# Explicit PSUM slot assignment in a fused attention and feed-forward kernel, with a reordered maxima schedule and the causal select moved to GpSimd

A Trainium2 kernel in Tile, reviewed for correctness before it was run.

## The reference

~~~python
import numpy as np
import jax
import jax.numpy as jnp
def _softmax(x, axis=-1):
    return jax.nn.softmax(x, axis=axis)
def _gelu(x):
    return jax.nn.gelu(x, approximate=True)
def _silu(x):
    return jax.nn.silu(x)
def _sigmoid(x):
    return jax.nn.sigmoid(x)
def _layernorm(x, axis=-1, eps=1e-05):
    m = jnp.mean(x, axis=axis, keepdims=True)
    v = jnp.var(x, axis=axis, keepdims=True)
    return (x - m) / jnp.sqrt(v + eps)
def _scatter_add(tgt, idx, src, axis=0):
    return tgt.at[idx].add(src)
def _segment_sum(src, seg, n):
    return jax.ops.segment_sum(src, seg, n)
kernel_name = 'mk_sandwich_d1_jaxref_r2_dba93c'
def setup_inputs(seed: int=0):
    np.random.seed(seed)
    _w = jnp.asarray
    def _L0_attn_setup():
        import math
        import jax, jax.numpy as jnp
        import numpy as np
        B, S, D, H = (2, 1024, 512, 16)
        HD = D // H
        key = jax.random.key(seed)
        k1, k2, k3 = jax.random.split(key, 3)
        h = jax.random.normal(k1, (B, S, D), dtype=jnp.float32)
        Wqvk = jax.random.normal(k2, (D, 3 * D), dtype=jnp.float32) * (1.0 / math.sqrt(D))
        Wo = jax.random.normal(k3, (D, D), dtype=jnp.float32) * (1.0 / math.sqrt(D))
        return {'h': h, 'Wqvk': Wqvk, 'Wo': Wo}
    _L0_attn_in = _L0_attn_setup()
    def _L0_ffn_setup():
        import jax, jax.numpy as jnp
        import numpy as np
        B, S, D_MODEL, D_FF = (4, 1024, 512, 2048)
        def _quantum_transform(hidden, theta, w_real, w_imag):
            imag = w_imag * jnp.sin(theta + hidden * 0.1)
            quantum_phase = jnp.cos(theta) * w_real + jnp.sin(theta) * w_imag
            return hidden + quantum_phase * imag * 0.1
        key = jax.random.key(seed)
        ks = jax.random.split(key, 8)
        return {'x': jax.random.normal(ks[0], (B, S, D_MODEL), dtype=jnp.float32), 'W1': jax.random.normal(ks[1], (D_MODEL, D_FF), dtype=jnp.float32) * (1.0 / np.sqrt(D_MODEL)), 'b1': jnp.zeros((D_FF,), dtype=jnp.float32), 'quantum_phases': jax.random.normal(ks[2], (D_FF,), dtype=jnp.float32) * (2.0 * np.pi), 'quantum_weights_real': jax.random.normal(ks[3], (D_FF,), dtype=jnp.float32) * 0.1, 'quantum_weights_imag': jax.random.normal(ks[4], (D_FF,), dtype=jnp.float32) * 0.1, 'W2': jax.random.normal(ks[5], (D_FF, D_MODEL), dtype=jnp.float32) * (1.0 / np.sqrt(D_FF)), 'b2': jnp.zeros((D_MODEL,), dtype=jnp.float32)}
    _L0_ffn_in = _L0_ffn_setup()
    _d = {'L0_attn_h': _L0_attn_in['h'], 'L0_attn_Wqvk': _L0_attn_in['Wqvk'], 'L0_attn_Wo': _L0_attn_in['Wo'], 'L0_ffn_W1': _L0_ffn_in['W1'], 'L0_ffn_b1': _L0_ffn_in['b1'], 'L0_ffn_quantum_phases': _L0_ffn_in['quantum_phases'], 'L0_ffn_quantum_weights_real': _L0_ffn_in['quantum_weights_real'], 'L0_ffn_quantum_weights_imag': _L0_ffn_in['quantum_weights_imag'], 'L0_ffn_W2': _L0_ffn_in['W2'], 'L0_ffn_b2': _L0_ffn_in['b2']}
    _x0 = _d['L0_attn_h']
    _d['L0_attn_h'] = jax.random.normal(jax.random.fold_in(jax.random.key(seed), 1), (8, 1024, 512), dtype=_x0.dtype)
    del _x0
    return _d
def reference(L0_attn_h, L0_attn_Wqvk, L0_attn_Wo, L0_ffn_W1, L0_ffn_b1, L0_ffn_quantum_phases, L0_ffn_quantum_weights_real, L0_ffn_quantum_weights_imag, L0_ffn_W2, L0_ffn_b2):
    def _L0_attn_ref(h, Wqvk, Wo):
        import math
        import jax, jax.numpy as jnp
        import numpy as np
        B, S, D, H = (2, 1024, 512, 16)
        HD = D // H
        b, s, d = h.shape
        qvk = (h @ Wqvk).reshape(b, s, 3, H, HD)
        q, v, k = (qvk[:, :, 0], qvk[:, :, 1], qvk[:, :, 2])
        scores = jnp.einsum('bshi,bthi->bsth', q, k)
        mask = jnp.where(jnp.arange(s)[None, :] > jnp.arange(s)[:, None], jnp.float32(-jnp.inf), jnp.float32(0.0))
        scores = scores + mask[None, :, :, None]
        scores = scores / math.sqrt(d)
        weights = jax.nn.softmax(scores, axis=2)
        wv = jnp.einsum('bsth,bthi->bshi', weights, v).reshape(b, s, d)
        return wv @ Wo
    def _L0_ffn_ref(x, W1, b1, quantum_phases, quantum_weights_real, quantum_weights_imag, W2, b2):
        import jax, jax.numpy as jnp
        import numpy as np
        B, S, D_MODEL, D_FF = (4, 1024, 512, 2048)
        def _quantum_transform(hidden, theta, w_real, w_imag):
            imag = w_imag * jnp.sin(theta + hidden * 0.1)
            quantum_phase = jnp.cos(theta) * w_real + jnp.sin(theta) * w_imag
            return hidden + quantum_phase * imag * 0.1
        hidden = jnp.einsum('bsd,df->bsf', x, W1) + b1
        q = _quantum_transform(hidden, quantum_phases, quantum_weights_real, quantum_weights_imag)
        act = jax.nn.relu(q)
        return jnp.einsum('bsf,fd->bsd', act, W2) + b2
    x = L0_attn_h
    x = x + _layernorm(_L0_attn_ref(_layernorm(x, axis=-1), L0_attn_Wqvk, L0_attn_Wo), axis=-1)
    x = x + _layernorm(_L0_ffn_ref(_layernorm(x, axis=-1), L0_ffn_W1, L0_ffn_b1, L0_ffn_quantum_phases, L0_ffn_quantum_weights_real, L0_ffn_quantum_weights_imag, L0_ffn_W2, L0_ffn_b2), axis=-1)
    return x
_drawn_inputs = setup_inputs
def setup_inputs(seed=0):
    import zlib
    import numpy as np
    out = dict(_drawn_inputs(seed))
    spreads = {'L0_ffn_b1': (0.0, 0.1), 'L0_ffn_b2': (0.0, 0.1)}
    factors = {'L0_ffn_quantum_phases': 8.0,
     'L0_ffn_quantum_weights_real': 39.4,
     'L0_ffn_quantum_weights_imag': 8.0}
    for name, (base, spread) in spreads.items():
        noise = np.random.default_rng([zlib.crc32(name.encode()), seed]).standard_normal(out[name].shape)
        drawn = base * np.exp(spread * noise) if base else spread * noise
        out[name] = jnp.asarray(drawn.astype(out[name].dtype))
    for name, factor in factors.items():
        out[name] = (out[name] * factor).astype(out[name].dtype)
    return out
~~~

## The kernel before

This version passed the check below.

~~~python
import math
from contextlib import ExitStack
import numpy as np
import concourse.bass as bass
import concourse.tile as tile
from concourse import mybir
from concourse.masks import make_identity
from concourse._compat import with_exitstack
F32 = mybir.dt.float32
BF16 = mybir.dt.bfloat16
AF = mybir.ActivationFunctionType
ALU = mybir.AluOpType
P = 128
NH = 16
EPS = 1e-5
BIG = 3.0e38
FMAX = 3.4028234663852886e38
C1 = 6.28125
C2 = float(np.float32(2.0 * math.pi - C1))
INV2PI = float(np.float32(1.0 / (2.0 * math.pi)))
MAGIC = 12582912.0
PI_IN = float(np.nextafter(np.float32(math.pi), np.float32(0)))
@with_exitstack
def kernel_body(
    ctx: ExitStack,
    tc: tile.TileContext,
    x_in: bass.AP,
    w_qvk: bass.AP,
    w_o: bass.AP,
    w1: bass.AP,
    b1: bass.AP,
    theta: bass.AP,
    w_real: bass.AP,
    w_imag: bass.AP,
    w2: bass.AP,
    b2: bass.AP,
    out: bass.AP,
):
    nc = tc.nc
    B, S, D = x_in.shape
    FF = w1.shape[1]
    HD = D // NH
    KC = D // P
    NT = S // P
    NFC = FF // P
    HALF = 512
    TPB = HALF // P
    HPG = P // HD
    NG = NH // HPG
    QSCALE = 1.0 / math.sqrt(D)
    HC = HPG // 2
    MPART = 3
    const = ctx.enter_context(tc.tile_pool(name="const", bufs=1))
    xp = ctx.enter_context(tc.tile_pool(name="xp", bufs=8))
    tp = ctx.enter_context(tc.tile_pool(name="tp", bufs=4))
    qkp = ctx.enter_context(tc.tile_pool(name="qkp", bufs=2))
    vp = ctx.enter_context(tc.tile_pool(name="vp", bufs=2))
    pp = ctx.enter_context(tc.tile_pool(name="pp", bufs=5))
    tmp = ctx.enter_context(tc.tile_pool(name="tmp", bufs=5))
    small = ctx.enter_context(tc.tile_pool(name="small", bufs=4))
    ps = ctx.enter_context(tc.tile_pool(name="ps", bufs=4, space=bass.MemoryType.PSUM))
    def matmul(*args, **kwargs):
        tc.keep_in_program_order(nc.tensor.matmul(*args, **kwargs))
    def transpose_on_pe(*args):
        tc.keep_in_program_order(nc.tensor.transpose(*args))
    def psum(shape, name, dtype=F32):
        return ps.tile(shape, dtype, tag="s", name=name)
    xt = {}
    def load_x(b, t):
        xt[b, t] = xp.tile([P, D], F32, tag="x", name=f"x_{b}_{t}")
        nc.sync.dma_start(xt[b, t], x_in[b, t * P : (t + 1) * P, :])
    for t in range(NT):
        load_x(0, t)
    wqvk_sb = const.tile([P, KC, 3 * D], F32, tag="wqvk", name="wqvk_sb")
    wo_sb = const.tile([P, KC, D], F32, tag="wo", name="wo_sb")
    w1_sb = const.tile([P, KC, FF], F32, tag="w1", name="w1_sb")
    w2_sb = const.tile([P, NFC, D], F32, tag="w2", name="w2_sb")
    wqvk_v = w_qvk.rearrange("(kc p) n -> p kc n", p=P)
    for part in (0, 2, 1):
        nc.scalar.dma_start(
            wqvk_sb[:, :, part * D : (part + 1) * D], wqvk_v[:, :, part * D : (part + 1) * D]
        )
    ident = const.tile([P, P], F32, tag="ident", name="ident")
    make_identity(nc, ident)
    ident_h = const.tile([P, P], BF16, tag="ident_h", name="ident_h")
    nc.vector.tensor_copy(ident_h, ident)
    mask = const.tile([P, HALF], BF16, tag="mask", name="mask")
    nc.gpsimd.memset(mask, 0.0)
    nc.gpsimd.affine_select(
        out=mask[:, HALF - P :],
        in_=mask[:, HALF - P :],
        compare_op=ALU.is_ge,
        fill=-BIG,
        base=0,
        pattern=[[-1, P]],
        channel_multiplier=1,
    )
    seen = const.tile([P, P], BF16, tag="seen", name="seen")
    nc.gpsimd.memset(seen, BIG)
    nc.gpsimd.affine_select(
        out=seen,
        in_=seen,
        compare_op=ALU.is_ge,
        fill=0.0,
        base=0,
        pattern=[[1, P]],
        channel_multiplier=-1,
    )
    mhalf = const.tile([P, TPB], F32, tag="mhalf", name="mhalf")
    nc.gpsimd.memset(mhalf, -0.5)
    ones = const.tile([P, HD], F32, tag="ones", name="ones")
    nc.gpsimd.memset(ones, 1.0)
    minus1 = const.tile([P, P], BF16, tag="minus1", name="minus1")
    nc.gpsimd.memset(minus1, -1.0)
    parts_q = []
    for n in range(2):
        t = const.tile([P, TPB, P], BF16, tag=f"parts_q{n}", name=f"parts_q{n}")
        nc.gpsimd.memset(t, 0.0)
        parts_q.append(t)
    prm_in = tmp.tile([4 * NFC, P], F32, tag="tmp", name="prm_in")
    for n, a in enumerate((b1, theta, w_real, w_imag)):
        nc.sync.dma_start(prm_in[n * NFC : (n + 1) * NFC, :], a.rearrange("(c p) -> c p", p=P))
    b2_sb = const.tile([P, D], F32, tag="b2", name="b2_sb")
    nc.sync.dma_start(b2_sb, b2.partition_broadcast(P))
    nc.scalar.dma_start(wo_sb, w_o.rearrange("(kc p) n -> p kc n", p=P))
    nc.scalar.dma_start(w1_sb, w1.rearrange("(kc p) n -> p kc n", p=P))
    nc.scalar.dma_start(w2_sb, w2.rearrange("(fc p) n -> p fc n", p=P))
    prm = const.tile([P, 4 * NFC], F32, tag="prm", name="prm")
    coef = const.tile([P, NFC], F32, tag="coef", name="coef")
    def reduce_angle(r, k, u, turns):
        if turns:
            nc.vector.tensor_scalar(k, u, INV2PI, turns, ALU.mult, ALU.add)
            nc.vector.tensor_scalar(k, k, MAGIC, MAGIC, ALU.add, ALU.subtract)
        else:
            nc.vector.tensor_scalar(k, u, INV2PI, MAGIC, ALU.mult, ALU.add)
            nc.vector.tensor_scalar(k, k, MAGIC, None, ALU.subtract)
        nc.vector.scalar_tensor_tensor(r, k, -C1, u, ALU.mult, ALU.add)
        nc.vector.scalar_tensor_tensor(r, k, -C2, r, ALU.mult, ALU.add)
    def clamp(r):
        nc.vector.tensor_scalar(r, r, PI_IN, -PI_IN, ALU.min, ALU.max)
    def prepare_parameters():
        pt = psum([P, 4 * NFC], "prm_t")
        transpose_on_pe(pt, prm_in, ident[: 4 * NFC, : 4 * NFC])
        nc.vector.tensor_copy(prm, pt)
        th, wr, wi = (prm[:, n * NFC : (n + 1) * NFC] for n in (1, 2, 3))
        room = tmp.tile([P, 4, NFC], F32, tag="tmp", name="prm_room")
        sn, cs, kk, kc = (room[:, n, :] for n in range(4))
        reduce_angle(sn, kk, th, 0.0)
        clamp(sn)
        nc.scalar.activation(sn, sn, AF.Sin)
        reduce_angle(cs, kc, th, 0.25)
        nc.vector.tensor_scalar(cs, cs, math.pi / 2, None, ALU.add)
        clamp(cs)
        nc.scalar.activation(cs, cs, AF.Sin)
        nc.vector.tensor_mul(cs, cs, wr)
        nc.vector.tensor_mul(sn, sn, wi)
        nc.vector.tensor_add(cs, cs, sn)
        nc.vector.scalar_tensor_tensor(coef, cs, 0.1, wi, ALU.mult, ALU.mult)
    def moments(src, mv):
        st = small.tile([P, 6], F32, tag="st", name="st", bufs=4)
        nc.vector.bn_stats(st, src)
        nc.vector.bn_aggr(mv, st)
    def rstd_of(mv, n):
        rs = small.tile([P, n], F32, tag=f"rs{n}", name="rs")
        nc.gpsimd.tensor_scalar(rs, mv[:, :, 1], EPS, None, ALU.add)
        nc.gpsimd.tensor_tensor(rs, rs, mhalf[:, :n], ALU.pow)
        return rs
    def normalised(dst, src, mv, rs):
        nc.vector.tensor_scalar(dst, src, mv[:, 0, 0:1], rs, ALU.subtract, ALU.mult)
    def one_mv():
        return small.tile([P, 1, 2], F32, tag="mv1", name="mv1", bufs=6)
    def staged(n, *stages):
        for s in range(n + len(stages) - 1):
            for k in reversed(range(len(stages))):
                if 0 <= s - k < n:
                    stages[k](s - k)
            yield True
    def norm_stages(source, own, dst, evacuate):
        mvs, rss, xns = {}, {}, {}
        def measure(t):
            mvs[t] = one_mv()
            moments(source(t), mvs[t][:, 0, :])
            rss[t] = rstd_of(mvs[t], 1)
        def scale(t):
            xns[t] = source(t) if own else tmp.tile([P, D], F32, tag="tmp", name="xn")
            normalised(xns[t], source(t), mvs[t], rss[t])
        def transpose(t):
            pt = psum([P, KC, P], "xn_t")
            for kc in range(KC):
                transpose_on_pe(pt[:, kc, :], xns[t][:, kc * P : (kc + 1) * P], ident)
            evacuate(dst(t), pt)
        return measure, scale, transpose
    def residual_stages(target, y):
        mvs, rss = {}, {}
        def measure(t):
            mvs[t] = one_mv()
            moments(y(t), mvs[t][:, 0, :])
            rss[t] = rstd_of(mvs[t], 1)
        def add(t):
            normalised(y(t), y(t), mvs[t], rss[t])
            nc.vector.tensor_add(target(t), target(t), y(t))
        return measure, add
    def advance(work, steps=1):
        for _ in range(steps):
            if next(work, None) is None:
                return
    def finish(work):
        for _ in work:
            pass
    xnT, qk, v = {}, {}, {}
    def columns(halves, t):
        return halves[t // TPB][:, :, (t % TPB) * P : (t % TPB + 1) * P]
    def norm1(b, again):
        for half in range(2):
            xnT[b, half] = tp.tile([P, KC, HALF], F32, tag="t", name=f"xnT_{b}_{half}")
        xs = {}
        def load(t):
            xs[t] = tmp.tile([P, D], F32, tag="tmp", name="xin")
            nc.sync.dma_start(xs[t], x_in[b, t * P : (t + 1) * P, :])
        stages = norm_stages(
            lambda t: xs[t] if again else xt[b, t],
            again,
            lambda t: columns([xnT[b, 0], xnT[b, 1]], t),
            nc.vector.tensor_copy if again else nc.scalar.copy,
        )
        return staged(NT, *((load,) if again else ()), *stages)
    def project_qkv(b, g):
        qk[b, g] = qkp.tile([P, 2, S], F32, tag="qk", name=f"qk_{b}_{g}")
        v[b, g] = vp.tile([P, NT, P], F32, tag="v", name=f"v_{b}_{g}")
        for half in range(2):
            pq = psum([P, 2, HALF], "pq")
            for n, part in enumerate((0, 2)):
                c0 = part * D + g * P
                for kc in range(KC):
                    matmul(
                        pq[:, n, :],
                        wqvk_sb[:, kc, c0 : c0 + P],
                        xnT[b, half][:, kc, :],
                        start=(kc == 0),
                        stop=(kc == KC - 1),
                    )
                    if kc % 2:
                        yield True
            tok = slice(half * HALF, (half + 1) * HALF)
            nc.scalar.activation(qk[b, g][:, 0, tok], pq[:, 0, :], AF.Copy, scale=QSCALE)
            nc.scalar.copy(qk[b, g][:, 1, tok], pq[:, 1, :])
        pv = psum([P, NT, P], "pv")
        c0 = D + g * P
        for t in range(NT):
            for kc in range(KC):
                matmul(
                    pv[:, t, :],
                    xnT[b, t // TPB][:, kc, (t % TPB) * P : (t % TPB + 1) * P],
                    wqvk_sb[:, kc, c0 : c0 + P],
                    start=(kc == 0),
                    stop=(kc == KC - 1),
                )
            if t % 2:
                yield True
        nc.scalar.copy(v[b, g], pv)
    MAX_UNITS = (
        ((4, 0),), ((5, 0),), ((0, 0), (2, 0)), ((6, 0),), ((3, 0),),
        ((1, 0), (5, 1)), ((4, 1), (6, 1)), ((7, 0),), ((7, 1),),
    )
    MAX_FILL = (1, 1, 2, 1, 1, 2, 2, 2)
    KEY_UNITS = (
        ((0,), (1, 3), (2,)),
        ((0,), (1,), (2,), (3,), (4,), (5, 7), (6,)),
    )
    def find_maxima(b, g, work):
        t = qk[b, g]
        mxs = [
            small.tile([P, c + 1, TPB, HPG], F32, tag=f"mx{c}", name="mx", bufs=2)
            for c in range(2)
        ]
        def split(c):
            top = mxs[c][:, 0]
            if c:
                nc.vector.tensor_tensor(top, top, mxs[c][:, 1], ALU.max)
            parts = parts_q[c].rearrange("p i (j r) -> p i j r", r=HD)
            for r in range(MPART):
                nc.vector.tensor_copy(parts[:, :, :, r], top)
                if r < MPART - 1:
                    nc.vector.tensor_tensor(top, top, parts[:, :, :, r], ALU.subtract)
        def maxima(blocks):
            scs = [psum([P, 2, HALF], "sc") for _ in range(HC)]
            at = 0
            placed = []
            for i, kc in blocks:
                k0 = kc * HALF
                n = min(HALF, (i + 1) * P - k0)
                for j in range(HPG):
                    r = slice(j * HD, (j + 1) * HD)
                    matmul(
                        scs[j // 2][:, j % 2, at : at + n],
                        t[r, 0, i * P : (i + 1) * P],
                        t[r, 1, k0 : k0 + n],
                        start=True,
                        stop=True,
                    )
                placed.append((i, kc, slice(at, at + n), n))
                at += n
            for k, sc in enumerate(scs):
                for i, kc, cols, n in placed:
                    mx = mxs[i // TPB][:, kc, i % TPB, 2 * k : 2 * k + 2]
                    if kc < i // TPB:
                        nc.vector.tensor_reduce(
                            out=mx, in_=sc[:, :, cols], op=ALU.max, axis=mybir.AxisListType.X
                        )
                        continue
                    for m in range(2):
                        nc.vector.tensor_tensor_reduce(
                            out=sc[:, m, cols],
                            in0=sc[:, m, cols],
                            in1=mask[:, HALF - n :],
                            scale=1.0,
                            scalar=-FMAX,
                            op0=ALU.add,
                            op1=ALU.max,
                            accum_out=mx[:, m : m + 1],
                        )
        for unit, fill in enumerate(MAX_FILL):
            maxima(MAX_UNITS[unit])
            if unit == 5:
                split(0)
            if unit == 7:
                mT = transpose_maxima(parts_q[0], nc.scalar.copy)
                fill -= g == NG - 1
            advance(work, fill)
        def close():
            maxima(MAX_UNITS[-1])
            split(1)
        return mT, close
    def transpose_maxima(parts, evacuate):
        pt = psum([P, TPB, P], "parts_t", BF16)
        for n in range(TPB):
            transpose_on_pe(pt[:, n, :], parts[:, n, :], ident_h)
        mT = small.tile([P, HALF], BF16, tag="mT", name="mT", bufs=2)
        evacuate(mT, pt.rearrange("p n t -> p (n t)"))
        return mT
    def weigh(b, g, c, keys, mT):
        t = qk[b, g]
        sts = [psum([P, 2, HALF], "st") for _ in range(HC)]
        at = 0
        placed, own = [], []
        for kb in keys:
            q0 = max(c * HALF, kb * P)
            n = (c + 1) * HALF - q0
            cols = slice(at, at + n)
            for j in range(HPG):
                r = slice(j * HD, (j + 1) * HD)
                matmul(
                    sts[j // 2][:, j % 2, cols],
                    minus1[r, :],
                    mT[r, HALF - n :],
                    start=True,
                    stop=False,
                )
            for j in range(HPG):
                r = slice(j * HD, (j + 1) * HD)
                matmul(
                    sts[j // 2][:, j % 2, cols],
                    t[r, 1, kb * P : (kb + 1) * P],
                    t[r, 0, q0 : q0 + n],
                    start=False,
                    stop=True,
                )
            if kb >= c * TPB:
                own.append(at)
            placed.append((kb, cols, n))
            at += n
        width, weights = at, []
        for st in sts:
            w = pp.tile([P, 2, HALF], F32, tag="p", name="w")
            nc.scalar.activation(w[:, :, :width], st[:, :, :width], AF.Exp)
            for at in own:
                square = w[:, :, at : at + P]
                nc.vector.tensor_tensor(
                    square, square, seen.unsqueeze(1).to_broadcast([P, 2, P]), ALU.min
                )
            weights.append(w)
        return weights, placed
    def weighted_values(acc, b, g, first, last, weights, placed):
        for part in range(2):
            for k, (kb, cols, n) in enumerate(placed):
                for j in range(HPG):
                    r = slice(j * HD, (j + 1) * HD)
                    matmul(
                        acc[r, part, HALF - n :],
                        ones if part else v[b, g][:, kb, r],
                        weights[j // 2][:, j % 2, cols],
                        start=first and k == 0,
                        stop=last and k == len(placed) - 1,
                    )
    def normalise(acc, dst):
        sums = tmp.tile([P, HALF], F32, tag="tmp", name="sums")
        nc.vector.transpose(sums, acc[:, 1, :])
        nc.scalar.copy(dst, acc[:, 0, :])
        yield True
        rinv = small.tile([P, HALF // HD], F32, tag="rinv", name="rinv", bufs=2)
        nc.vector.reciprocal(rinv, sums.rearrange("p (n r) -> p n r", r=HD)[:, :, 0])
        nc.vector.transpose(
            sums.rearrange("p (n r) -> p n r", r=HD),
            rinv.unsqueeze(2).to_broadcast([P, HALF // HD, HD]),
        )
        nc.vector.tensor_tensor(dst, dst, sums, ALU.mult)
        yield True
    def attention(b, wvT, after):
        late = [None]
        def flush():
            if late[0] is not None:
                late[0]()
                late[0] = None
        def projections(g):
            if g + 1 < NG:
                return project_qkv(b, g + 1)
            if g + 1 == NG and b + 1 < B:
                return project_qkv(b + 1, 0)
            return iter(())
        rests = []
        def settle():
            while rests:
                finish(rests.pop(0))
        work = projections(0)
        for g in range(NG):
            mT, close = find_maxima(b, g, work)
            mTs = [mT]
            more, first = after(g)
            at = 0
            for c in range(2):
                acc = None
                units = KEY_UNITS[c]
                for u, keys in enumerate(units):
                    weights, placed = weigh(b, g, c, keys, mTs[c])
                    if at == 0:
                        close()
                    flush()
                    if at > 1:
                        settle()
                    if at == 2:
                        mTs.append(transpose_maxima(parts_q[1], nc.vector.tensor_copy))
                    if acc is None:
                        acc = psum([P, 2, HALF], "acc")
                    def step(acc=acc, u=u, last=u == len(units) - 1, weights=weights,
                             placed=placed, c=c, g=g):
                        weighted_values(acc, b, g, u == 0, last, weights, placed)
                        if last:
                            rests.append(normalise(acc, wvT[c][:, g, :]))
                            advance(rests[-1])
                    late[0] = step
                    if at >= first:
                        advance(more)
                    at += 1
            finish(work)
            work = projections(g + 1)
            advance(work)
            flush()
            if g == NG - 1:
                settle()
            finish(more)
    def finish_block(b, half, wvT, x2T):
        x2T[half] = tp.tile([P, KC, HALF], F32, tag="t", name=f"x2T_{b}_{half}")
        ys = {}
        def project(t):
            y = psum([P, D], "y")
            for kc in range(KC):
                matmul(
                    y,
                    wvT[:, kc, t * P : (t + 1) * P],
                    wo_sb[:, kc, :],
                    start=(kc == 0),
                    stop=(kc == KC - 1),
                )
            ys[t] = tmp.tile([P, D], F32, tag="tmp", name="yp")
            nc.scalar.copy(ys[t], y)
        def x(t):
            return xt[b, half * TPB + t]
        measure, add = residual_stages(x, lambda t: ys[t])
        return staged(
            TPB,
            lambda t: (project(t), measure(t)),
            add,
            *norm_stages(x, False, lambda t: x2T[half][:, :, t * P : (t + 1) * P], nc.scalar.copy),
        )
    def feed_forward(b, x2T, between):
        LAG = 2
        ys, hids, phs, us, ks = {}, {}, {}, {}, {}
        def hidden(c):
            half, fc = divmod(c, NFC)
            n, pair = c % 2, c // 2
            if n == 0:
                phs[pair] = psum([P, 2, HALF], "ph")
                hids[pair] = pp.tile([P, 2, HALF], F32, tag="p", name="hid")
                us[pair] = pp.tile([P, 2, HALF], F32, tag="p", name="u")
                ks[pair] = pp.tile([P, 2, HALF], F32, tag="p", name="k")
            ph, hid, u, k = (x[pair][:, n, :] for x in (phs, hids, us, ks))
            for kc in range(KC):
                matmul(
                    ph,
                    w1_sb[:, kc, fc * P : (fc + 1) * P],
                    x2T[half][:, kc, :],
                    start=(kc == 0),
                    stop=(kc == KC - 1),
                )
            nc.scalar.activation(hid, ph, AF.Identity, bias=prm[:, fc : fc + 1])
            nc.vector.tensor_scalar(
                u, hid, 0.1, prm[:, NFC + fc : NFC + fc + 1], ALU.mult, ALU.add
            )
            reduce_angle(u, k, u, 0.0)
            clamp(u)
            nc.scalar.activation(u, u, AF.Sin)
            nc.vector.scalar_tensor_tensor(hid, u, coef[:, fc : fc + 1], hid, ALU.mult, ALU.add)
            nc.vector.tensor_scalar(hid, hid, 0.0, None, ALU.max)
        def accumulate(c):
            half, fc = divmod(c, NFC)
            for t in range(TPB):
                if fc == 0 and t % 2 == 0:
                    ys[half, t // 2] = psum([P, 2, D], "ys")
                matmul(
                    ys[half, t // 2][:, t % 2, :],
                    hids[c // 2][:, c % 2, t * P : (t + 1) * P],
                    w2_sb[:, fc, :],
                    start=(fc == 0),
                    stop=(fc == NFC - 1),
                )
        def end(half):
            ybs = []
            for t in range(TPB):
                yb = tmp.tile([P, D], F32, tag="tmp", name="yb")
                nc.vector.tensor_add(yb, ys[half, t // 2][:, t % 2, :], b2_sb)
                ybs.append(yb)
            def store(t):
                i = half * TPB + t
                nc.sync.dma_start(out[b, i * P : (i + 1) * P, :], xt.pop((b, i)))
                if b + 1 < B:
                    load_x(b + 1, i)
            return staged(
                TPB,
                *residual_stages(lambda t: xt[b, half * TPB + t], lambda t: ybs[t]),
                store,
            )
        rest = iter(())
        for c in range(2 * NFC + LAG):
            if c == NFC:
                finish(between)
            if c < 2 * NFC:
                hidden(c)
            if c >= LAG:
                accumulate(c - LAG)
            if c - LAG == NFC - 1:
                rest = end(0)
            elif c > 1:
                advance(between)
                advance(rest)
        finish(rest)
        return end(1)
    finish(norm1(0, False))
    prepare_parameters()
    finish(project_qkv(0, 0))
    rest = iter(())
    for b in range(B):
        wvT = [tp.tile([P, KC, HALF], F32, tag="t", name=f"wvT_{b}_{n}") for n in range(2)]
        x2T = {}
        def after(g, b=b, wvT=wvT, x2T=x2T, rest=rest):
            if g == 0:
                return rest, 1
            if g == NG - 2 and b + 1 < B:
                return norm1(b + 1, True), 0
            if g == NG - 1:
                return finish_block(b, 0, wvT[0], x2T), len(KEY_UNITS[0]) + 1
            return iter(()), 0
        attention(b, wvT, after)
        rest = feed_forward(b, x2T, finish_block(b, 1, wvT[1], x2T))
    finish(rest)
_INS = [
    "L0_attn_h",
    "L0_attn_Wqvk",
    "L0_attn_Wo",
    "L0_ffn_W1",
    "L0_ffn_b1",
    "L0_ffn_quantum_phases",
    "L0_ffn_quantum_weights_real",
    "L0_ffn_quantum_weights_imag",
    "L0_ffn_W2",
    "L0_ffn_b2",
]
_OUTS = [((8, 1024, 512), "float32")]
def kernel(**inputs):
    import numpy as _np
    import concourse.bacc as _bacc
    import concourse.tile as _tile
    from concourse import mybir as _mybir
    from concourse.bass_utils import run_bass_kernel_spmd as _run
    nc = _bacc.Bacc("TRN2", target_bir_lowering=False, num_devices=1)
    arrays, args = {}, []
    for name in _INS:
        a = _np.ascontiguousarray(inputs[name])
        arrays[f"in_{name}_dram"] = a
        args.append(
            nc.dram_tensor(
                f"in_{name}_dram", a.shape, _mybir.dt.from_np(a.dtype), kind="ExternalInput"
            ).ap()
        )
    for i, (shape, dtype) in enumerate(_OUTS):
        dt = _mybir.dt.from_np(_np.dtype(dtype))
        args.append(nc.dram_tensor(f"out_{i}_dram", shape, dt, kind="ExternalOutput").ap())
    with _tile.TileContext(nc) as tc:
        kernel_body(tc, *args)
    r = _run(nc, [arrays], core_ids=[0])
    got = tuple(r.results[0][f"out_{i}_dram"] for i in range(len(_OUTS)))
    return got[0]
~~~

## The change

The four-buffer PSUM tag becomes four single-buffer tags. A free list kept while the kernel is traced hands them out, and each new tile takes the slot drained longest ago. The maxima units are reordered so that the whole maxima phase ends before the weights begin, and projection steps now yield after their evacuation. The causal clean-up of the diagonal weight blocks moves from a VectorE min against a constant to a GpSimd `affine_select`, with the GpSimd work held in program order. The removed constant pays for small dedicated tiles in the parameter preparation.

~~~diff
--- before.py
+++ after.py
@@ -57,15 +57,22 @@
     vp = ctx.enter_context(tc.tile_pool(name="vp", bufs=2))
     pp = ctx.enter_context(tc.tile_pool(name="pp", bufs=5))
     tmp = ctx.enter_context(tc.tile_pool(name="tmp", bufs=5))
     small = ctx.enter_context(tc.tile_pool(name="small", bufs=4))
-    ps = ctx.enter_context(tc.tile_pool(name="ps", bufs=4, space=bass.MemoryType.PSUM))
+    ps = ctx.enter_context(tc.tile_pool(name="ps", bufs=1, space=bass.MemoryType.PSUM))
+    free_slots = list(range(4))
+    slot_of = {}
+    def psum(shape, name, dtype=F32):
+        slot = free_slots.pop(0)
+        t = ps.tile(shape, dtype, tag=f"s{slot}", name=name)
+        slot_of[id(t)] = slot, t
+        return t
+    def drained(t):
+        free_slots.append(slot_of.pop(id(t))[0])
     def matmul(*args, **kwargs):
         tc.keep_in_program_order(nc.tensor.matmul(*args, **kwargs))
     def transpose_on_pe(*args):
         tc.keep_in_program_order(nc.tensor.transpose(*args))
-    def psum(shape, name, dtype=F32):
-        return ps.tile(shape, dtype, tag="s", name=name)
     xt = {}
     def load_x(b, t):
         xt[b, t] = xp.tile([P, D], F32, tag="x", name=f"x_{b}_{t}")
         nc.sync.dma_start(xt[b, t], x_in[b, t * P : (t + 1) * P, :])
@@ -93,19 +100,8 @@
         fill=-BIG,
         base=0,
         pattern=[[-1, P]],
         channel_multiplier=1,
-    )
-    seen = const.tile([P, P], BF16, tag="seen", name="seen")
-    nc.gpsimd.memset(seen, BIG)
-    nc.gpsimd.affine_select(
-        out=seen,
-        in_=seen,
-        compare_op=ALU.is_ge,
-        fill=0.0,
-        base=0,
-        pattern=[[1, P]],
-        channel_multiplier=-1,
     )
     mhalf = const.tile([P, TPB], F32, tag="mhalf", name="mhalf")
     nc.gpsimd.memset(mhalf, -0.5)
     ones = const.tile([P, HD], F32, tag="ones", name="ones")
@@ -141,14 +137,17 @@
     def prepare_parameters():
         pt = psum([P, 4 * NFC], "prm_t")
         transpose_on_pe(pt, prm_in, ident[: 4 * NFC, : 4 * NFC])
         nc.vector.tensor_copy(prm, pt)
+        drained(pt)
         th, wr, wi = (prm[:, n * NFC : (n + 1) * NFC] for n in (1, 2, 3))
-        room = tmp.tile([P, 4, NFC], F32, tag="tmp", name="prm_room")
-        sn, cs, kk, kc = (room[:, n, :] for n in range(4))
+        sn = small.tile([P, NFC], F32, tag="sn", name="sn", bufs=1)
+        cs = small.tile([P, NFC], F32, tag="cs", name="cs", bufs=1)
+        kk = small.tile([P, NFC], F32, tag="kk", name="kk", bufs=2)
         reduce_angle(sn, kk, th, 0.0)
         clamp(sn)
         nc.scalar.activation(sn, sn, AF.Sin)
+        kc = small.tile([P, NFC], F32, tag="kk", name="kc", bufs=2)
         reduce_angle(cs, kc, th, 0.25)
         nc.vector.tensor_scalar(cs, cs, math.pi / 2, None, ALU.add)
         clamp(cs)
         nc.scalar.activation(cs, cs, AF.Sin)
@@ -161,10 +160,10 @@
         nc.vector.bn_stats(st, src)
         nc.vector.bn_aggr(mv, st)
     def rstd_of(mv, n):
         rs = small.tile([P, n], F32, tag=f"rs{n}", name="rs")
-        nc.gpsimd.tensor_scalar(rs, mv[:, :, 1], EPS, None, ALU.add)
-        nc.gpsimd.tensor_tensor(rs, rs, mhalf[:, :n], ALU.pow)
+        tc.keep_in_program_order(nc.gpsimd.tensor_scalar(rs, mv[:, :, 1], EPS, None, ALU.add))
+        tc.keep_in_program_order(nc.gpsimd.tensor_tensor(rs, rs, mhalf[:, :n], ALU.pow))
         return rs
     def normalised(dst, src, mv, rs):
         nc.vector.tensor_scalar(dst, src, mv[:, 0, 0:1], rs, ALU.subtract, ALU.mult)
     def one_mv():
@@ -188,8 +187,9 @@
             pt = psum([P, KC, P], "xn_t")
             for kc in range(KC):
                 transpose_on_pe(pt[:, kc, :], xns[t][:, kc * P : (kc + 1) * P], ident)
             evacuate(dst(t), pt)
+            drained(pt)
         return measure, scale, transpose
     def residual_stages(target, y):
         mvs, rss = {}, {}
         def measure(t):
@@ -238,13 +238,15 @@
                         xnT[b, half][:, kc, :],
                         start=(kc == 0),
                         stop=(kc == KC - 1),
                     )
-                    if kc % 2:
+                    if kc % 2 and (n, kc) != (1, KC - 1):
                         yield True
             tok = slice(half * HALF, (half + 1) * HALF)
             nc.scalar.activation(qk[b, g][:, 0, tok], pq[:, 0, :], AF.Copy, scale=QSCALE)
             nc.scalar.copy(qk[b, g][:, 1, tok], pq[:, 1, :])
+            drained(pq)
+            yield True
         pv = psum([P, NT, P], "pv")
         c0 = D + g * P
         for t in range(NT):
             for kc in range(KC):
@@ -254,16 +256,18 @@
                     wqvk_sb[:, kc, c0 : c0 + P],
                     start=(kc == 0),
                     stop=(kc == KC - 1),
                 )
-            if t % 2:
+            if t % 2 and t < NT - 1:
                 yield True
         nc.scalar.copy(v[b, g], pv)
+        drained(pv)
+        yield True
     MAX_UNITS = (
-        ((4, 0),), ((5, 0),), ((0, 0), (2, 0)), ((6, 0),), ((3, 0),),
-        ((1, 0), (5, 1)), ((4, 1), (6, 1)), ((7, 0),), ((7, 1),),
+        ((4, 0),), ((7, 1),), ((5, 0),), ((3, 0),), ((0, 0), (2, 0)),
+        ((4, 1), (6, 1)), ((1, 0), (5, 1)), ((6, 0),), ((7, 0),),
     )
-    MAX_FILL = (1, 1, 2, 1, 1, 2, 2, 2)
+    MAX_FILL = (1, 1, 1, 1, 1, 2, 2, 1, 1)
     KEY_UNITS = (
         ((0,), (1, 3), (2,)),
         ((0,), (1,), (2,), (3,), (4,), (5, 7), (6,)),
     )
@@ -281,9 +285,9 @@
             for r in range(MPART):
                 nc.vector.tensor_copy(parts[:, :, :, r], top)
                 if r < MPART - 1:
                     nc.vector.tensor_tensor(top, top, parts[:, :, :, r], ALU.subtract)
-        def maxima(blocks):
+        for unit, (blocks, fill) in enumerate(zip(MAX_UNITS, MAX_FILL)):
             scs = [psum([P, 2, HALF], "sc") for _ in range(HC)]
             at = 0
             placed = []
             for i, kc in blocks:
@@ -318,26 +322,23 @@
                             op0=ALU.add,
                             op1=ALU.max,
                             accum_out=mx[:, m : m + 1],
                         )
-        for unit, fill in enumerate(MAX_FILL):
-            maxima(MAX_UNITS[unit])
-            if unit == 5:
+                drained(sc)
+            if unit == 6:
                 split(0)
-            if unit == 7:
+            if unit == 8:
                 mT = transpose_maxima(parts_q[0], nc.scalar.copy)
-                fill -= g == NG - 1
-            advance(work, fill)
-        def close():
-            maxima(MAX_UNITS[-1])
-            split(1)
-        return mT, close
+            advance(work, fill - (g == NG - 1 and unit == 0))
+        split(1)
+        return mT
     def transpose_maxima(parts, evacuate):
         pt = psum([P, TPB, P], "parts_t", BF16)
         for n in range(TPB):
             transpose_on_pe(pt[:, n, :], parts[:, n, :], ident_h)
         mT = small.tile([P, HALF], BF16, tag="mT", name="mT", bufs=2)
         evacuate(mT, pt.rearrange("p n t -> p (n t)"))
+        drained(pt)
         return mT
     def weigh(b, g, c, keys, mT):
         t = qk[b, g]
         sts = [psum([P, 2, HALF], "st") for _ in range(HC)]
@@ -372,13 +373,21 @@
         width, weights = at, []
         for st in sts:
             w = pp.tile([P, 2, HALF], F32, tag="p", name="w")
             nc.scalar.activation(w[:, :, :width], st[:, :, :width], AF.Exp)
+            drained(st)
             for at in own:
                 square = w[:, :, at : at + P]
-                nc.vector.tensor_tensor(
-                    square, square, seen.unsqueeze(1).to_broadcast([P, 2, P]), ALU.min
+                select = nc.gpsimd.affine_select(
+                    out=square,
+                    in_=square,
+                    compare_op=ALU.is_ge,
+                    fill=0.0,
+                    base=0,
+                    pattern=[[0, 2], [1, P]],
+                    channel_multiplier=-1,
                 )
+                tc.keep_in_program_order(select)
             weights.append(w)
         return weights, placed
     def weighted_values(acc, b, g, first, last, weights, placed):
         for part in range(2):
@@ -395,8 +404,9 @@
     def normalise(acc, dst):
         sums = tmp.tile([P, HALF], F32, tag="tmp", name="sums")
         nc.vector.transpose(sums, acc[:, 1, :])
         nc.scalar.copy(dst, acc[:, 0, :])
+        drained(acc)
         yield True
         rinv = small.tile([P, HALF // HD], F32, tag="rinv", name="rinv", bufs=2)
         nc.vector.reciprocal(rinv, sums.rearrange("p (n r) -> p n r", r=HD)[:, :, 0])
         nc.vector.transpose(
@@ -422,24 +432,23 @@
             while rests:
                 finish(rests.pop(0))
         work = projections(0)
         for g in range(NG):
-            mT, close = find_maxima(b, g, work)
-            mTs = [mT]
+            mTs = [find_maxima(b, g, work)]
             more, first = after(g)
             at = 0
             for c in range(2):
                 acc = None
                 units = KEY_UNITS[c]
                 for u, keys in enumerate(units):
                     weights, placed = weigh(b, g, c, keys, mTs[c])
                     if at == 0:
-                        close()
-                    flush()
-                    if at > 1:
-                        settle()
+                        advance(work)
                     if at == 2:
                         mTs.append(transpose_maxima(parts_q[1], nc.vector.tensor_copy))
+                    flush()
+                    if at:
+                        settle()
                     if acc is None:
                         acc = psum([P, 2, HALF], "acc")
                     def step(acc=acc, u=u, last=u == len(units) - 1, weights=weights,
                              placed=placed, c=c, g=g):
@@ -472,8 +481,9 @@
                     stop=(kc == KC - 1),
                 )
             ys[t] = tmp.tile([P, D], F32, tag="tmp", name="yp")
             nc.scalar.copy(ys[t], y)
+            drained(y)
         def x(t):
             return xt[b, half * TPB + t]
         measure, add = residual_stages(x, lambda t: ys[t])
         return staged(
@@ -502,8 +512,10 @@
                     start=(kc == 0),
                     stop=(kc == KC - 1),
                 )
             nc.scalar.activation(hid, ph, AF.Identity, bias=prm[:, fc : fc + 1])
+            if n:
+                drained(phs[pair])
             nc.vector.tensor_scalar(
                 u, hid, 0.1, prm[:, NFC + fc : NFC + fc + 1], ALU.mult, ALU.add
             )
             reduce_angle(u, k, u, 0.0)
@@ -527,8 +539,10 @@
             ybs = []
             for t in range(TPB):
                 yb = tmp.tile([P, D], F32, tag="tmp", name="yb")
                 nc.vector.tensor_add(yb, ys[half, t // 2][:, t % 2, :], b2_sb)
+                if t % 2:
+                    drained(ys[half, t // 2])
                 ybs.append(yb)
             def store(t):
                 i = half * TPB + t
                 nc.sync.dma_start(out[b, i * P : (i + 1) * P, :], xt.pop((b, i)))
~~~

## The check

The check is the build for the chip, then a run in the instruction-level simulator with its race detector on. The run must end, and the outputs must be finite and agree with the reference within bounds. The ways it can end:

A. it passes
B. a data race: two accesses to the same memory (SBUF, PSUM or DRAM) that nothing orders, a PSUM bank conflict among them
C. a semaphore race: a wait that different increments can meet, or an increment or clear that is not ordered with a wait and can change what the wait sees
D. deadlock or hang: instructions wait on each other for ever, whether the build finds the cycle, the simulator stops, or the run times out
E. NaN or inf turns up in an output or on the way
F. wrong values: finite, but they differ from the reference by more than the check allows
G. a read of memory that was never written or still holds another tile's data, or an access out of bounds
H. the build refuses the kernel: no space, an operand or instruction that the hardware rules do not allow, or a check of the builder such as low-precision accumulation
I. the chip stops the program with an error

## The review, before the run

**PSUM free list, the riskiest part.** `free_slots.pop(0)` raises if a fifth tile is live during tracing, and an early `drained` could close a cycle on a one-buffer tag.
- Attention, maxima phase: two `sc` plus at most one `pq` or `pv` gives 3. Both `sc` are drained before `transpose_maxima` and `advance(work, ...)`.
- Attention, weights phase: two `st`, one `acc` and at most one projection tile give 4. `weigh` drains its own pair before anything else allocates.
- At `at == 3` the old `acc` is still held during `weigh`. `flush()` then drains it through `normalise` before the new `acc` is taken.
- At the end of a group, `advance(work)` takes `pq` while `acc` is live, and `flush()` follows. The count is 2, plus one transient.
- Feed-forward: two `ys`, one `ph` and one transient `y` or `xn_t` give exactly 4. `end(0)` frees both `ys` at c=17, and the next pair is taken at c=18.

**Is `drained` ever early?** No. It follows the `Exp` on `st`, all reductions of each `sc`, both reads of `acc`, both `pq` copies, the n=1 read of `ph`, and the odd-t add for `ys`. Every later tile on a tag therefore has its first write traced after the last access of the earlier one. Trace order is a feasible schedule, and the kept PE order agrees with it.

**Banks.** Each tag's largest tile is 4 KiB, which is two banks. Four tags use the eight banks that the Trainium skill's "PSUM — Partial Sum Buffer" gives. The four heads still write four distinct banks.

**Projection step counts.** `project_qkv` now yields 4+4+4 = 12 times, the last one after `drained(pv)`.
- `MAX_FILL` sums to 11, and `at == 0` adds one, giving 12.
- Groups after the first also get one step at the end of the previous group. The last group subtracts one, giving 1+10+1 = 12.
- `qk` and `v` for group g+2 are therefore first written after group g's last use, within `bufs=2`.
- The early step of `project_qkv(b+1, 0)` reads half 0 only. By then `norm1` has run ten steps and transposed t=0..6.

**Other rotating pools.**
- `p`: four weight tiles are live against five. In feed-forward it is one old `hid` plus three.
- `tmp`: three `xin` plus `sums`, or three `yb` plus `sums`, is 4 of 5.
- `t`: `x2T` is first written one staged step after the last read of the `wvT` half it replaces.
- `mT`, `mx0`, `mx1` and `rinv`: two suffice.

**Maxima order.** All twelve (i, kc) blocks are still present, and shared units are 128+384, 384+128 in total or 256+256 columns wide, so each is 512. `split(0)` runs after unit 6, by which time i=0..3 are complete. `split(1)` runs after unit 8. `parts_q[1]` is transposed at `at == 2`, before any c=1 weight needs it.

**Causal select.** Partition is key and column is query. `pattern=[[0, 2], [1, P]]` with multiplier -1 keeps j-p >= 0 and fills 0.0, the same set as `seen`. The shape matches [P, 2, P], and `square` is written F32 SBUF, so GpSimd never touches PSUM. The PE reads `w` later under tracked dependencies. Kept GpSimd order follows the trace, so it adds no cycle.

**SBUF space.** The old total is about 212,640 bytes per partition with 32-byte padding. The Trainium skill's "SBUF — State Buffer" leaves about 208 KiB, or 212,992. Removing `seen` returns 256 bytes; `sn`, `cs` and two `kk` cost 64×4 = 256. The total is unchanged.

**Numerics and uninitialised reads.** The arithmetic is the same. Start and stop flags are unchanged, and each PSUM read covers written columns.

**Least trust:** the hand-kept slot list in feed-forward, which runs at exactly four. `keep_in_program_order` on GpSimd instructions is also new here, though nothing suggests that it is tied to one engine.

A 89%, B 2%, C 1%, D 3%, E 0.5%, F 1.5%, G 1%, H 1.5%, I 0.5%

Forecast: A.

## The result

The version passed the check. It also gave the right result on a Trainium2 chip.

## An earlier try

An earlier version of this change deadlocked:

~~~text
DeadlockException: Deadlock detected!
Tile mv1_225 (needed by I-228, InstBNStatsAggregate from kernel.py::161) is waiting for a slot of tag 'mv1' (without tag= or offset=, a tile's tag is its name) of pool 'small' (bufs=6); all of that tag's slots are held by mv1_141, mv1_150, mv1_165, mv1_180, mv1_195, mv1_210.
Tile x_1_0_3068 (needed by I-3069, InstDMACopy from kernel.py::78) is waiting for a slot of tag 'x' of pool 'xp' (bufs=8); all of that tag's slots are held by x_0_0_82, x_0_1_84, x_0_2_86, x_0_3_88, x_0_4_90, x_0_5_92, x_0_6_94, x_0_7_96.
If the tiles on a line above must be live at the same time, raise bufs= for their tag or give some of them another tag.
  line 622, in kernel: with _tile.TileContext(nc) as tc:
~~~

From that version to this one:

~~~diff
--- before.py
+++ after.py
@@ -161,11 +161,8 @@
         nc.vector.bn_aggr(mv, st)
     def rstd_of(mv, n):
         rs = small.tile([P, n], F32, tag=f"rs{n}", name="rs")
-        for op in (
-            nc.gpsimd.tensor_scalar(rs, mv[:, :, 1], EPS, None, ALU.add),
-            nc.gpsimd.tensor_tensor(rs, rs, mhalf[:, :n], ALU.pow),
-        ):
-            tc.keep_in_program_order(op)
+        tc.keep_in_program_order(nc.gpsimd.tensor_scalar(rs, mv[:, :, 1], EPS, None, ALU.add))
+        tc.keep_in_program_order(nc.gpsimd.tensor_tensor(rs, rs, mhalf[:, :n], ALU.pow))
         return rs
     def normalised(dst, src, mv, rs):
         nc.vector.tensor_scalar(dst, src, mv[:, 0, 0:1], rs, ALU.subtract, ALU.mult)
@@ -242,12 +239,13 @@
                         start=(kc == 0),
                         stop=(kc == KC - 1),
                     )
-                    if kc % 2:
+                    if kc % 2 and (n, kc) != (1, KC - 1):
                         yield True
             tok = slice(half * HALF, (half + 1) * HALF)
             nc.scalar.activation(qk[b, g][:, 0, tok], pq[:, 0, :], AF.Copy, scale=QSCALE)
             nc.scalar.copy(qk[b, g][:, 1, tok], pq[:, 1, :])
             drained(pq)
+            yield True
         pv = psum([P, NT, P], "pv")
         c0 = D + g * P
         for t in range(NT):
@@ -259,10 +257,11 @@
                     start=(kc == 0),
                     stop=(kc == KC - 1),
                 )
-            if t % 2:
+            if t % 2 and t < NT - 1:
                 yield True
         nc.scalar.copy(v[b, g], pv)
         drained(pv)
+        yield True
     MAX_UNITS = (
         ((4, 0),), ((7, 1),), ((5, 0),), ((3, 0),), ((0, 0), (2, 0)),
         ((4, 1), (6, 1)), ((1, 0), (5, 1)), ((6, 0),), ((7, 0),),
~~~

## Which parts matter

Each of these was run through the same check:

- the change without its part at lines 145 to 166 (from `th, wr, wi = (prm[:, n * NFC : (n + 1) * NFC] for n in (1, 2, 3))`) of the kernel before: was refused by the build ("IndexError: pop from empty list /   line 172, in staged: stages[k](s - k) /   line 488, in <lambda>: lambda t: (project(t), measure(t)),")
- the change without its part at lines 192 to 265 (from `return measure, scale, transpose`) of the kernel before: was refused by the build ("IndexError: pop from empty list /   line 207, in finish: for _ in work: /   line 175, in staged: stages[k](s - k)")

## Why

**Earlier try.** The numbers in the dump can be counted.
- One `measure` takes seven numbers: `mv1`, `st`, two VectorE instructions, `rs`, two GpSimd instructions. The next `scale` takes two and `transpose` six.
- Starting at 141, the tiles of `norm1(0, False)` are 141, 150, 165, 180, 195, 210, 225, the numbers printed. So `mv1_225` is t=6 and the six holders are t=0 to 5.

The holder t=0 comes first in code order and the waiter six trips later. The waiter waits for t=0's readers: `tensor_scalar` in `rstd_of`, and `normalised`, which also needs `rs`. No waiter on `rs1` or `tmp` is listed, so those readers lacked a predecessor, not a slot. `x_1_0` comes much later in the code and waits for `x_0_0`, which the stalled first normalisation still needs.

Projection starts only after this `norm1` is traced, so its yields are an unlikely cause. The other difference is `rstd_of`. The old tuple traced both GpSimd instructions before either was passed to `tc.keep_in_program_order`. If that call ties an instruction to what is already traced on its engine, `tensor_scalar` would wait for the `tensor_tensor` that needs its result. Passing each instruction on at once closes that gap. How the call works inside is not shown, and neither edit was run alone.

**Slot list.** Two runs show that `free_slots` must balance.
- Without the part from line 192, `drained(pt)` is missing in `norm_stages`. Transposes t=0 to 3 use up four slots, and t=4 pops an empty list inside `finish`, as the message says.
- Without the part from line 145, `drained(pt)` is missing in `prepare_parameters`, so three slots remain. Three are enough for attention, where the peak is two `st` with `acc` or `pv`, or two `sc` with `pq` or `pv`. At c=2 of `feed_forward`, `ph`, two `ys` and then `y` need four. The failure at `project(t)` fits, though the printed trace does not name `feed_forward`. It supports the count of exactly four.

**Single-buffer tags.** Every `drained` is traced after the last access of its tile, for example after the `Exp` on `st` and after both reads of `acc`. The next tile on a tag is therefore traced after the last reader of the old one, and the kept PE order agrees. A `drained(acc)` moved before `nc.scalar.copy(dst, acc[:, 0, :])`, with a `yield` between the two, could make the next tile wait for an instruction traced after it (not run).

**Projection steps.** Twelve yields meet twelve advances: eleven from `MAX_FILL` plus one at `at == 0` in the first group. Later groups start one step early and drop one in the last group, where the count is 1+10+1. The last yield follows `drained(pv)`, so no projection tile stays live through the weights phase. With the old yields `pv` would have stayed live there in the first group of each block, and in the last group while another block follows, making four with two `st` and `acc`.

**Causal select.** `pattern=[[0, 2], [1, P]]` with `channel_multiplier=-1` keeps query >= key. A masked `Exp` is replaced by 0.0, not multiplied by it. A multiply by zero could give NaN on a chip if the `Exp` had overflowed (not run).

**Not settled.** No run isolates the new `MAX_UNITS` order, the `affine_select`, or the separate `sn`, `cs` and `kk` tiles.

## On a chip

This version also gave the right result on a Trainium2 chip, which still samples only the timing met there. The Trainium skill's "GPSIMD Engine Reference" says that consecutive Pool instructions do not hold the eight cores together; by the code, both `rstd_of` instructions and the in-place select work on matching partitions, so no core needs another core's output.

## The review in hindsight

The forecast was right. The deciding step was the slot count, above all "two `ys`, one `ph` and one transient `y` or `xn_t` give exactly 4". The run with one slot lost failed in `project`, which fits that count.

The rule that trace order is a feasible schedule was sound for the printed code. The review rested "Kept GpSimd order follows the trace, so it adds no cycle" on it without looking at where `keep_in_program_order` is called relative to the tracing of its argument. The earlier try suggests that this position matters; here each instruction is passed to the call before another GpSimd instruction is traced, so the conclusion stood.

One gap is real and harmless here. "The arithmetic is the same" passes over that the old `min` with `seen` also capped kept values at `BIG`, while `affine_select` leaves them alone. Kept scores do not exceed the subtracted maximum beyond rounding, so their `Exp` is about 1 at most and the cap was idle. The review did not work that out, nor the overflow of masked entries.

## What to carry to other kernels

When buffer slots are handed out by a list at trace time, count the live tiles at the fullest point and check that every tile is returned once, after its last reader; here one missing return was enough to empty the list. Where instructions are pinned to program order, check that each is pinned as it is traced and not after a dependent one; an earlier try that pinned a pair late deadlocked, though another edit changed with it. In a slot deadlock, count the tile numbers back to loop trips first: the oldest holder is the first place to look for the work that stopped.
